# A change to a kernel

A Trainium2 kernel in Tile for eight cores. Each change is traced through the code before it is run; then its result is given, and at the end why.

## The inputs

From the reference program:

~~~python
kernel_name = 'mk_conv_preact_d1_conv_nchw512_a931c7'
_drawn_inputs = setup_float32
def setup_float32(seed: int = 0):
    np.random.seed(seed)
    _w = jnp.asarray
    def _rec_inputs():
        import jax
        import jax.numpy as jnp
        _gk = jax.random.key(0)
        x = -7.109e-05 + 0.9999 * jax.random.normal(jax.random.fold_in(_gk, 1), (8, 512, 128, 128), jnp.float32)
        return x
    x = _rec_inputs()
    def _L0_conv_setup():
        import jax, jax.numpy as jnp
        import numpy as np
        GROUPS = 32
        C = 512
        CG = C // GROUPS
        B, H, W = (8, 128, 128)
        EPS = 1e-05
        def _gn(x, w, b):
            m = jnp.mean(x, axis=(2, 3), keepdims=True)
            v = jnp.mean((x - m) ** 2, axis=(2, 3), keepdims=True)
            xn = (x - m) * jax.lax.rsqrt(v + EPS)
            return xn * w[None, :, None, None] + b[None, :, None, None]
        def _conv1x1(x, w, b):
            return jnp.einsum('nchw,oc->nohw', x, w) + b[None, :, None, None]
        key = jax.random.key(0)
        ks = jax.random.split(key, 12)
        s = lambda k, shape: jax.random.normal(k, shape, dtype=jnp.float32) * 0.05
        return {'x': jax.random.normal(ks[0], (B, C, H, W), dtype=jnp.float32), 'w_cc': s(ks[1], (CG, 2 * CG)), 'b_cc': s(ks[2], (CG,)), 'gn1_w': jnp.ones((CG,), jnp.float32), 'gn1_b': jnp.zeros((CG,), jnp.float32), 'w_s1': s(ks[3], (CG, CG)), 'b_s1': s(ks[4], (CG,)), 'w_ph': s(ks[5], (CG, CG)), 'b_ph': s(ks[6], (CG,)), 'w_pw': s(ks[7], (CG, CG)), 'b_pw': s(ks[8], (CG,)), 'w_s3': s(ks[9], (CG, CG, 3, 3)), 'b_s3': s(ks[10], (CG,)), 'gn2_w': jnp.ones((CG,), jnp.float32), 'gn2_b': jnp.zeros((CG,), jnp.float32)}
    _L0_conv_all = _L0_conv_setup()
    _L0_conv_in = {k: v for k, v in _L0_conv_all.items() if k in ('w_cc', 'b_cc', 'gn1_w', 'gn1_b', 'w_s1', 'b_s1', 'w_ph', 'b_ph', 'w_pw', 'b_pw', 'w_s3', 'b_s3', 'gn2_w', 'gn2_b', )}
    del _L0_conv_all
    return {
        "x": x,
        "L0_conv_w_cc": _L0_conv_in["w_cc"],
        "L0_conv_b_cc": _L0_conv_in["b_cc"],
        "L0_conv_gn1_w": _L0_conv_in["gn1_w"],
        "L0_conv_gn1_b": _L0_conv_in["gn1_b"],
        "L0_conv_w_s1": _L0_conv_in["w_s1"],
        "L0_conv_b_s1": _L0_conv_in["b_s1"],
        "L0_conv_w_ph": _L0_conv_in["w_ph"],
        "L0_conv_b_ph": _L0_conv_in["b_ph"],
        "L0_conv_w_pw": _L0_conv_in["w_pw"],
        "L0_conv_b_pw": _L0_conv_in["b_pw"],
        "L0_conv_w_s3": _L0_conv_in["w_s3"],
        "L0_conv_b_s3": _L0_conv_in["b_s3"],
        "L0_conv_gn2_w": _L0_conv_in["gn2_w"],
        "L0_conv_gn2_b": _L0_conv_in["gn2_b"],
    }
def setup_float32(seed=0):
    import zlib
    import numpy as np
    out = dict(_drawn_inputs(seed))
    spreads = {'L0_conv_gn1_w': (1.0, 0.2),
     'L0_conv_gn1_b': (0.0, 0.8),
     'L0_conv_gn2_w': (1.0, 0.6),
     'L0_conv_gn2_b': (0.0, 0.8)}
    factors = {'L0_conv_w_s1': 22.983,
     'L0_conv_b_s1': 8.0,
     'L0_conv_w_ph': 8.0,
     'L0_conv_b_ph': 8.0,
     'L0_conv_w_pw': 8.0,
     'L0_conv_b_pw': 8.0,
     'L0_conv_b_s3': 64.0}
    for name, (base, spread) in spreads.items():
        noise = np.random.default_rng([zlib.crc32(name.encode()), seed]).standard_normal(out[name].shape)
        drawn = base * np.exp(spread * noise) if base else spread * noise
        out[name] = jnp.asarray(drawn.astype(out[name].dtype))
    for name, factor in factors.items():
        out[name] = (out[name] * factor).astype(out[name].dtype)
    return out
def setup_inputs():
    return {k: jnp.asarray(v).astype(jnp.bfloat16) for k, v in setup_float32(0).items()}
~~~

## The kernel

This version passes the check below.

~~~python
import numpy as np
from concourse import mybir
import concourse.bass as bass
from concourse.replica_groups import get_dma_mask_from_physical, logical_to_physical_core_id
BF = mybir.dt.bfloat16
F32 = mybir.dt.float32
ALU = mybir.AluOpType
ACTF = mybir.ActivationFunctionType
AX = mybir.AxisListType
STEPS = 35
ROOT = 11
SLOTS = 3
GROUPS = 256
NPIX = 16384
EPS = 1e-5
assert 7 * STEPS + ROOT == GROUPS
def input_shard_spec():
    return {}
def _low_bit(mask):
    return mask & -mask
def _tables():
    p = np.arange(128)
    rb, c = p // 16, p % 16
    same = (rb[:, None] == np.arange(8)[None, :]).astype(np.float32)
    dn = (rb[:, None] + 1 == np.arange(8)[None, :]).astype(np.float32)
    up = (rb[:, None] - 1 == np.arange(8)[None, :]).astype(np.float32)
    mask = np.concatenate([same, dn, up], 1)
    avg_all = np.full((128, 128), 1.0 / (128 * 2048), np.float32)
    avg_ch = (c[:, None] == c[None, :]).astype(np.float32) / 8.0
    rep = np.zeros((128, 128), np.float32)
    rep[:16] = (np.arange(16)[:, None] == c[None, :])
    return np.concatenate([mask, avg_all, avg_ch, rep], 1).astype(np.float32)
def kernel(tc, ins, outs):
    nc = tc.nc
    x, out = ins["x"], outs[0]
    xv = x[:, :, :, :].rearrange("b (g c) (s r q) w -> (b g) r c s (q w)", c=16, r=8, q=2)
    ov = out[:, :, :, :].rearrange("b (g c) (s r q) w -> (b g) r c s (q w)", c=16, r=8, q=2)
    pid_sp = nc.sync.partition_id()
    pid_act = nc.scalar.partition_id()
    sync_dep = mybir.DependencyInfo(mybir.DependencyClass.Sync, mybir.DependencyReason.DATA)
    tab = nc.inline_tensor(_tables(), "tab")
    from contextlib import ExitStack
    with ExitStack() as es:
        const = es.enter_context(tc.tile_pool(name="const", bufs=1))
        work = es.enter_context(tc.tile_pool(name="work", bufs=2))
        small = es.enter_context(tc.tile_pool(name="small", bufs=4))
        ypool = es.enter_context(tc.tile_pool(name="yp", bufs=3, space=bass.MemoryType.PSUM))
        ppool = es.enter_context(tc.tile_pool(name="pp", bufs=1, space=bass.MemoryType.PSUM))
        qpool = es.enter_context(tc.tile_pool(name="pq", bufs=1, space=bass.MemoryType.PSUM))
        NX = 9
        xts = [const.tile([128, 16, 128], BF, name=f"xt{i}") for i in range(NX)]
        def load(k):
            xt = xts[k % NX]
            src = xv[bass.ds((pid_act * STEPS + (ROOT - 1 - k + GROUPS)) % GROUPS, 1)]
            nc.scalar.dma_start(out=xt[:].rearrange("p (s q) w -> p s (q w)", q=2), in_=src.rearrange("g r c s f -> (g r) c s f"),
                                **({"cond": (pid_act != 0)} if k >= ROOT else {}))
        def flat(t):
            return t[:].rearrange("p h w -> p (h w)")
        def mat(ap):
            return ap.rearrange("p r o -> p (r o)")
        load(0)
        warmup = const.tile([128, 512], BF, name="warmup")
        nc.vector.memset(warmup[:], 0.0)
        def param(n):
            return ins["L0_conv_" + n]
        wT = const.tile([16, 2, 16], BF, name="wT")
        nc.sync.dma_start(out=wT[:, 0], in_=param("w_ph")[:, :].rearrange("o j -> j o"))
        nc.sync.dma_start(out=wT[:, 1], in_=param("w_pw")[:, :].rearrange("o j -> j o"))
        w1 = const.tile([16, 16], BF, name="w1")
        nc.gpsimd.dma_start(out=w1[:], in_=param("w_s1")[:, :])
        b1 = const.tile([16, 1], BF, name="b1")
        nc.gpsimd.dma_start(out=b1[:], in_=param("b_s1")[:].rearrange("(c o) -> c o", o=1))
        vb = const.tile([128, 5], BF, name="vb")
        for i, n in enumerate(["b_ph", "b_pw", "gn1_b", "gn2_w", "gn2_b"]):
            nc.gpsimd.dma_start(out=vb[:, i:i + 1], in_=param(n)[:].rearrange("(r c o) -> r c o", r=1, o=1).to_broadcast([8, 16, 1]))
        w3c = const.tile([16, 16, 9], BF, name="w3c")
        nc.sync.dma_start(out=w3c[:], in_=param("w_s3")[:, :, :, :].rearrange("o c a b -> c o (a b)"))
        T = const.tile([128, 24 + 3 * 128], F32, name="T")
        nc.sync.dma_start(out=T[:], in_=tab[:, :])
        mask, avg_all, avg_ch = T[:, 0:24], T[:, 24:152], T[:, 152:280]
        w3b = const.tile([128, 16, 9], BF, name="w3b")
        rep = const.tile([16, 128], BF, name="rep")
        mhalf = const.tile([128, 1], F32, name="mhalf")
        nc.vector.memset(mhalf[:], -0.5)
        epst = const.tile([128, 2], F32, name="epst")
        nc.vector.memset(epst[:, 0:1], 0.0)
        nc.vector.memset(epst[:, 1:2], EPS)
        warm = const.tile([128, 1], F32, name="warm")
        nc.scalar.activation(warm[:], mhalf[:], ACTF.Sigmoid)
        load(1)
        w1r = const.tile([16, 8, 16], BF, name="w1r")
        wTr = const.tile([16, 2, 8, 16], BF, name="wTr")
        comp = const.tile([128, 34], F32, name="comp")
        vec = const.tile([128, 5], F32, name="vec")
        whc = const.tile([128, 32], F32, name="whc")
        wh = const.tile([128, 8, 16], BF, name="wh")
        ww = const.tile([128, 8, 16], BF, name="ww")
        pb = const.tile([128, 2], F32, name="pb")
        cw = const.tile([128, 1], F32, name="cw")
        gn2w, gn2b = vec[:, 3:4], vec[:, 4:5]
        def gate_weights_mm():
            nc.vector.tensor_copy(w1r[:], w1[:].rearrange("k (r c) -> k r c", r=1).to_broadcast([16, 8, 16]))
            nc.vector.tensor_copy(wTr[:], wT[:].rearrange("k s (r o) -> k s r o", r=1).to_broadcast([16, 2, 8, 16]))
            pc = qpool.tile([128, 512], F32, name="pq")
            nc.tensor.matmul(pc[:, 0:32], mat(w1r[:]), wT[:].rearrange("k s o -> k (s o)"), start=True, stop=True)
            for s in range(2):
                nc.tensor.matmul(pc[:, 32 + s:33 + s], mat(wTr[:, s]), b1[:], start=True, stop=True)
            nc.vector.tensor_copy(rep[:], T[0:16, 280:408])
            nc.tensor.matmul(pc[:, 64:208], rep[:], w3c[:].rearrange("c o t -> c (o t)"), start=True, stop=True)
            return pc
        def gate_weights(pc):
            nc.vector.tensor_copy(comp[:], pc[:, 0:34])
            nc.vector.tensor_scalar(whc[:], comp[:, 0:32], 1.0 / 128, None, ALU.mult)
            nc.vector.tensor_copy(ww[:], whc[:, 16:32].rearrange("p (r o) -> p r o", r=1).to_broadcast([128, 8, 16]))
            same3 = mask[:, 0:8].rearrange("p (r o) -> p r o", o=1).to_broadcast([128, 8, 16])
            nc.vector.tensor_tensor(wh[:], whc[:, 0:16].rearrange("p (r o) -> p r o", r=1).to_broadcast([128, 8, 16]), same3, ALU.mult)
        def biases():
            nc.vector.tensor_copy(vec[:], vb[:])
            nc.vector.tensor_tensor(pb[:], comp[:, 32:34], vec[:, 0:2], ALU.add)
        def channel_weight():
            nc.scalar.activation(cw[:], vec[:, 2:3], ACTF.Sigmoid)
        wown = const.tile([128, 3, 8, 16], BF, name="wown")
        wadj = [const.tile([128, 3, 8, 16], BF, name=f"wadj{q}") for q in range(2)]
        wcor = [const.tile([128, 3, 2, 16], BF, name=f"wcor{q}") for q in range(2)]
        t1 = [const.tile([128, 3, 8, 16], F32, name=f"t1{q}") for q in range(2)]
        t2 = [const.tile([128, 3, 8, 16], F32, name=f"t2{q}") for q in range(2)]
        def taps(a, n):
            return w3b[:, :, 3 * a:3 * a + 3].rearrange("p (r o) b -> p b r o", r=1).to_broadcast([128, 3, n, 16])
        def band(i):
            return mask[:, 8 * i:8 * i + 8].rearrange("p (b r o) -> p b r o", b=1, o=1).to_broadcast([128, 3, 8, 16])
        def conv_weights(pc):
            nc.vector.tensor_copy(w3b[:].rearrange("p o t -> p (o t)"), pc[:, 64:208])
            nc.vector.tensor_tensor(wown[:], taps(1, 8), band(0), ALU.mult)
        def conv_weights_adjacent(eng, q):
            eng.tensor_tensor(t1[q][:], taps(2 - 2 * q, 8), band(0), ALU.mult)
            eng.tensor_tensor(t2[q][:], taps(2 * q, 8), band(1 + q), ALU.mult)
            eng.tensor_tensor(wadj[q][:], t1[q][:], t2[q][:], ALU.add)
            eng.memset(wcor[q][:], 0.0)
            eng.tensor_tensor(wcor[q][:, :, q:q + 1, :], taps(2 * q, 1),
                              mask[:, 7 - 7 * q:8 - 7 * q].rearrange("p (b r o) -> p b r o", b=1, r=1).to_broadcast([128, 3, 1, 16]), ALU.mult)
        def warm_pe(n):
            y = ypool.tile([128, 2, 4, 128], F32, name="y")
            for _ in range(n):
                nc.tensor.matmul(y[:, 0], warmup[:, 0:128], warmup[:], start=True, stop=True)
        NSX = 2
        sxs = [const.tile([128, 16, 132], BF, name=f"sx{i}") for i in range(NSX)]
        for t in sxs:
            nc.vector.memset(t[:, :, 0:2], 0.0)
            nc.vector.memset(t[:, :, 130:132], 0.0)
        slots = [[const.tile([128, 2048], BF, name=f"slot{i}_{r}") for r in range(7)] for i in range(SLOTS)]
        all_slots = [t[:] for s in slots for t in s]
        cc = es.enter_context(tc.collective(replica_groups=[list(range(8))], shared_outs=all_slots, sems=SLOTS * 8 + 1))
        recv = [cc.sems[7 * i:7 * i + 7] for i in range(SLOTS)]
        cred = cc.sems[7 * SLOTS:8 * SLOTS]
        sig = cc.sems[8 * SLOTS]
        stores = []
        def pairs(ap):
            return ap.rearrange("p (s q) w -> p q s w", q=2)
        def store(i, tile_ap):
            d = nc.sync.dma_start(out=ov[i], in_=tile_ap.rearrange("p (s f) -> p s f", s=8), cond=(pid_sp == 0))
            if len(stores) >= 4:
                tc.add_manual_dep(d.ins, stores[-4].ins.name, sync_dep, reason="keep the queues short for the signals")
            stores.append(d)
        class Group:
            def __init__(self, k):
                self.x = xts[k % NX]
        live = [Group(k) for k in range(STEPS)]
        def halve(k):
            g = live[k]
            g.h1 = work.tile([128, 16, 64], F32, name="h1")
            (nc.gpsimd if k else nc.vector).tensor_tensor(g.h1[:], g.x[:, :, 0:64], g.x[:, :, 64:128], ALU.add)
        def square(k):
            g = live[k]
            g.st = small.tile([128, 2], F32, name="st")
            junk = work.tile([128, 2048], BF, name="junk", bufs=1)
            nc.scalar.activation(junk[:], flat(g.x), ACTF.Square, accum_out=g.st[:, 1:2])
        def rowsum(k):
            g = live[k]
            g.rows = small.tile([128, 16], F32, name="rows")
            nc.vector.tensor_reduce(g.rows[:], g.h1[:], AX.X, ALU.add)
            nc.vector.tensor_reduce(g.st[:, 0:1], g.rows[:], AX.X, ALU.add)
        def stats_mm(k, pp):
            g = live[k]
            g.pp = pp
            nc.tensor.matmul(pp[:, 144:146], avg_all, g.st[:], start=True, stop=True)
        def stats_var(k):
            g = live[k]
            g.me = small.tile([128, 2], F32, name="me")
            nc.vector.tensor_tensor(g.me[:], g.pp[:, 144:146], epst[:], ALU.add)
            var = small.tile([128, 1], F32, name="var")
            nc.vector.scalar_tensor_tensor(var[:], g.me[:, 0:1], g.me[:, 0:1], g.me[:, 1:2], ALU.mult, ALU.subtract, reverse1=True)
            g.rs = small.tile([128, 1], F32, name="rs")
            nc.gpsimd.tensor_tensor(g.rs[:], var[:], mhalf[:], ALU.pow)
            g.m128 = small.tile([128, 1], F32, name="m128")
            nc.vector.tensor_scalar(g.m128[:], g.me[:, 0:1], 128.0, None, ALU.mult)
        def normalise(k):
            g = live[k]
            g.xn = work.tile([128, 16, 128], BF, name="xn", bufs=3)
            nc.vector.tensor_scalar(flat(g.xn), flat(g.x), g.me[:, 0:1], g.rs[:], ALU.subtract, ALU.mult)
        def normalise_rows(k):
            g = live[k]
            g.rowsn = small.tile([128, 16], BF, name="rowsn")
            nc.vector.tensor_scalar(g.rowsn[:], g.rows[:], g.m128[:], g.rs[:], ALU.subtract, ALU.mult)
        def gate_mm(k, pp):
            g = live[k]
            g.pg = pp
            for j in range(16):
                nc.tensor.matmul(pp[:, 0:128], mat(ww[:]), g.xn[:, j, :], start=(j == 0), stop=(j == 15))
            nc.tensor.matmul(pp[:, 128:144], mat(wh[:]), g.rowsn[:], start=True, stop=True)
        def gates(k):
            g = live[k]
            g.pw = small.tile([128, 128], BF, name="pw")
            nc.scalar.activation(g.pw[:], g.pg[:, 0:128], ACTF.Sigmoid, bias=pb[:, 1:2])
            g.ph = small.tile([128, 16, 2], BF, name="ph")
            nc.scalar.activation(g.ph[:], g.pg[:, 128:144].rearrange("p (h t) -> p h t", t=1).to_broadcast([128, 16, 2]),
                                 ACTF.Sigmoid, bias=pb[:, 0:1])
        def gate_w(k, r=slice(0, 16)):
            g = live[k]
            if r.start == 0:
                g.sx1 = work.tile([128, 16, 128], BF, name="sx1")
            n = r.stop - r.start
            nc.vector.tensor_tensor(g.sx1[:, r, :], g.xn[:, r, :], g.pw[:].rearrange("p (r w) -> p r w", r=1).to_broadcast([128, n, 128]), ALU.mult)
        def gate_h(k, r=slice(0, 16)):
            g = live[k]
            g.sx = sxs[k % NSX]
            n = r.stop - r.start
            nc.vector.tensor_tensor(g.sx[:, r, 2:130].rearrange("p h (w t) -> p h w t", t=2),
                                    g.sx1[:, r, :].rearrange("p h (w t) -> p h w t", t=2),
                                    g.ph[:, r, :].rearrange("p h (w t) -> p h w t", w=1).to_broadcast([128, n, 64, 2]), ALU.mult)
        def weigh(k):
            g = live[k]
            g.xc = work.tile([128, 16, 128], BF, name="xc")
            nc.scalar.activation(flat(g.xc), flat(g.xn), ACTF.Identity, scale=cw[:])
        def mains(k, h):
            g = live[k]
            if h == 0:
                g.y = []
                g.bst = small.tile([128, 4, 6], F32, name="bst")
            y = ypool.tile([128, 2, 4, 128], F32, name="y")
            g.y.append(y)
            src = pairs(g.sx[:, 8 * h:8 * h + 8, :])
            for i in range(2):
                for q in range(2):
                    p, W = (1 - q, wadj[q]) if i else (q, wown)
                    for b in range(3):
                        nc.tensor.matmul(y[:, q], mat(W[:, b]), src[:, p, :, 1 + b:129 + b], start=(i == 0 and b == 0), stop=(i == 1 and b == 2))
                        yield
        def corners(k, h):
            g = live[k]
            y = g.y[h]
            src = pairs(g.sx[:])
            for b in range(3):
                for q in range(2):
                    lo, hi = (max(4 * h, 1), 4 * h + 4) if q == 0 else (4 * h, min(4 * h + 4, 7))
                    d = 2 * q - 1
                    K = slice(96, 128) if q == 0 else slice(0, 32)
                    M = slice(0, 32) if q == 0 else slice(96, 128)
                    nc.tensor.matmul(y[M, q, lo - 4 * h:hi - 4 * h, :], wcor[q][K, b].rearrange("p r o -> p (r o)"),
                                     src[K, 1 - q, lo + d:hi + d, 1 + b:129 + b], start=False, stop=True, skip_group_check=True)
        def conv_stats(k, h):
            g = live[k]
            for q in range(2):
                nc.vector.bn_stats(g.bst[:, 2 * h + q, :], g.y[h][:, q].rearrange("p s w -> p (s w)"))
        def conv_aggr(k):
            g = live[k]
            g.mv = small.tile([128, 2], F32, name="mv")
            nc.vector.bn_aggr(g.mv[:], g.bst[:].rearrange("p a b -> p (a b)"))
            nc.vector.scalar_tensor_tensor(g.mv[:, 1:2], g.mv[:, 0:1], g.mv[:, 0:1], g.mv[:, 1:2], ALU.mult, ALU.add)
        def conv_mm(k):
            g = live[k]
            g.pq = qpool.tile([128, 512], F32, name="pq")
            nc.tensor.matmul(g.pq[:, 0:2], avg_ch, g.mv[:], start=True, stop=True)
        def conv_scale(k):
            g = live[k]
            me2 = small.tile([128, 2], F32, name="me2")
            nc.vector.tensor_tensor(me2[:], g.pq[:, 0:2], epst[:], ALU.add)
            var2 = small.tile([128, 1], F32, name="var2")
            nc.vector.scalar_tensor_tensor(var2[:], me2[:, 0:1], me2[:, 0:1], me2[:, 1:2], ALU.mult, ALU.subtract, reverse1=True)
            rs2 = small.tile([128, 1], F32, name="rs2")
            nc.gpsimd.tensor_tensor(rs2[:], var2[:], mhalf[:], ALU.pow)
            g.me2, g.rs2 = me2, rs2
        def conv_shift(k):
            g = live[k]
            g.a2 = small.tile([128, 1], F32, name="a2")
            nc.vector.tensor_scalar(g.a2[:], g.rs2[:], gn2w, None, ALU.mult)
            g.b2 = small.tile([128, 1], F32, name="b2")
            nc.vector.scalar_tensor_tensor(g.b2[:], g.me2[:, 0:1], g.a2[:], gn2b, ALU.mult, ALU.subtract, reverse1=True)
        def spatial(k, h):
            g = live[k]
            if h == 0:
                g.s = work.tile([128, 16, 128], BF, name="s")
                g.res = work.tile([128, 2048], BF, name="res", bufs=3)
            nc.scalar.activation(pairs(g.s[:, 8 * h:8 * h + 8, :]), g.y[h][:], ACTF.Sigmoid, bias=g.b2[:], scale=g.a2[:])
        def product(k, h):
            g = live[k]
            r = slice(8 * h, 8 * h + 8)
            nc.vector.tensor_tensor(g.s[:, r, :], g.s[:, r, :], g.xc[:, r, :], ALU.mult)
        def residual(k, h):
            g = live[k]
            r, f = slice(8 * h, 8 * h + 8), slice(1024 * h, 1024 * h + 1024)
            (nc.gpsimd if k else nc.vector).tensor_tensor(g.res[:, f], flat(g.s)[:, f], flat(g.x)[:, f], ALU.add)
        def send(k):
            g = live[k]
            res = g.res
            sk = slots[k % SLOTS]
            for arm in tc.SwitchCoreId([mybir.EngineType.Pool], n=128):
                rank = arm.logical % 8
                root = arm.logical - rank
                rp = logical_to_physical_core_id(root)
                if rank:
                    if k >= SLOTS:
                        cc.wait_inc(cred[k % SLOTS], 1, block_collective=True)
                    cc.remote_dma(sk[rank - 1][:], res[:], remote_sem=recv[k % SLOTS][rank - 1], pid=rp % 8,
                                  routing_id=arm.pa.rid, dma_engine_mask=get_dma_mask_from_physical(int(arm), rp))
                else:
                    peers = [logical_to_physical_core_id(root + r) for r in range(1, 8)]
                    if k == 0:
                        cc.wait_entry_barrier(synchronizes=all_slots)
                    if k >= SLOTS:
                        for i, p in enumerate(peers):
                            cc.remote_sem_update(cred[k % SLOTS], pid=p % 8, routing_id=arm.pa.rid,
                                                 dma_engine_mask=_low_bit(get_dma_mask_from_physical(rp, p)),
                                                 release=[sk[i][:]], local_sem=sig)
                        cc.wait_inc(sig, 7, block_collective=True)
                    for i, p in enumerate(peers):
                        cc.wait_inc(recv[k % SLOTS][i], get_dma_mask_from_physical(p, rp).bit_count(), acquire=[sk[i][:]])
            if k < ROOT:
                store(ROOT - 1 - k, res[:])
            for r in range(7):
                store((r + 1) * STEPS + ROOT - 1 - k, sk[r][:])
        lo, hi, both = slice(0, 8), slice(8, 16), slice(0, 16)
        def step(k):
            def on(f, j, *args):
                if 0 <= j < STEPS:
                    f(j, *args)
            on(conv_stats, k - 1, 1)
            on(normalise_rows, k + 1)
            on(conv_aggr, k - 1)
            on(normalise, k + 1)
            on(weigh, k)
            on(square, k + 2)
            if NX - 2 <= k + 6 < STEPS:
                load(k + 6)
            m0 = mains(k, 0) if k < STEPS else iter(())
            for _ in range(8):
                next(m0, None)
            on(conv_mm, k - 1)
            for _ in m0:
                pass
            on(conv_scale, k - 1)
            on(rowsum, k + 2)
            on(conv_shift, k - 1)
            on(corners, k, 0)
            on(conv_stats, k, 0)
            pp = ppool.tile([128, 512], F32, name="pp") if k + 1 < STEPS else None
            on(gate_mm, k + 1, pp)
            on(stats_mm, k + 2, pp)
            on(spatial, k - 1, 0)
            on(gates, k + 1)
            on(spatial, k - 1, 1)
            on(halve, k + 3)
            on(product, k - 1, 0)
            if k == 1:
                on(residual, k - 1, 0)
                on(product, k - 1, 1)
                on(residual, k - 1, 1)
                on(send, k - 1)
            on(stats_var, k + 2)
            if k > 1:
                on(residual, k - 1, 0)
            on(gate_w, k + 1)
            on(gate_h, k + 1)
            if k < STEPS:
                for _ in mains(k, 1):
                    pass
            on(corners, k, 1)
            if k > 1:
                on(product, k - 1, 1)
                on(residual, k - 1, 1)
                on(send, k - 1)
        def fill():
            warm_pe(7)
            pc = gate_weights_mm()
            warm_pe(3)
            halve(0)
            square(0)
            halve(1)
            square(1)
            rowsum(0)
            pp = ppool.tile([128, 512], F32, name="pp")
            stats_mm(0, pp)
            warm_pe(3)
            gate_weights(pc)
            stats_var(0)
            conv_weights(pc)
            conv_weights_adjacent(nc.gpsimd, 0)
            conv_weights_adjacent(nc.gpsimd, 1)
            normalise(0)
            normalise_rows(0)
            biases()
            pp = ppool.tile([128, 512], F32, name="pp")
            gate_mm(0, pp)
            gates(0)
            channel_weight()
            rowsum(1)
            stats_mm(1, pp)
            warm_pe(3)
            square(2)
            gate_w(0, lo)
            gate_h(0, lo)
            gate_w(0, hi)
            gate_h(0, hi)
            for _ in mains(0, 0):
                pass
            corners(0, 0)
            stats_var(1)
            normalise(1)
            normalise_rows(1)
            weigh(0)
            halve(2)
            m1 = mains(0, 1)
            for _ in range(6):
                next(m1)
            pp = ppool.tile([128, 512], F32, name="pp")
            gate_mm(1, pp)
            for _ in m1:
                pass
            conv_stats(0, 0)
            gates(1)
            rowsum(2)
            stats_mm(2, pp)
            corners(0, 1)
            gate_w(1)
            gate_h(1)
            stats_var(2)
            halve(3)
        for k in range(2, NX - 2):
            load(k)
        E = mybir.EngineType
        with tc.manual_schedule(engines={E.PE, E.DVE, E.Activation, E.Pool}):
            fill()
            for k in range(1, STEPS + 1):
                step(k)
~~~

## The check

Each version is built for the chip and then run in the instruction-level simulator with its race detector on. The run must end, and the outputs must be finite and agree with the reference within bounds. A version can fail by a data race, a semaphore race, a deadlock, NaN or inf, wrong values, a read of memory that it has not written, or a refusal by the build. The simulator fills memory that was never written with NaN and refuses most reads of bytes that still belong to an earlier tile. Tile gives a tile its slot at its first write; tiles of one tag take their slots in the order in which the code first writes them, while other ready work may be reordered; a deadlock over slots is found when the kernel is built.

## Change 1, to the kernel above

~~~diff
--- before.py
+++ after.py
@@ -9,7 +9,7 @@
 AX = mybir.AxisListType
 STEPS = 35
 ROOT = 11
-SLOTS = 3
+SLOTS = 4
 GROUPS = 256
 NPIX = 16384
 EPS = 1e-5
@@ -47,7 +47,7 @@
         ypool = es.enter_context(tc.tile_pool(name="yp", bufs=3, space=bass.MemoryType.PSUM))
         ppool = es.enter_context(tc.tile_pool(name="pp", bufs=1, space=bass.MemoryType.PSUM))
         qpool = es.enter_context(tc.tile_pool(name="pq", bufs=1, space=bass.MemoryType.PSUM))
-        NX = 9
+        NX = 7
         xts = [const.tile([128, 16, 128], BF, name=f"xt{i}") for i in range(NX)]
         def load(k):
             xt = xts[k % NX]
@@ -122,8 +122,8 @@
         wown = const.tile([128, 3, 8, 16], BF, name="wown")
         wadj = [const.tile([128, 3, 8, 16], BF, name=f"wadj{q}") for q in range(2)]
         wcor = [const.tile([128, 3, 2, 16], BF, name=f"wcor{q}") for q in range(2)]
-        t1 = [const.tile([128, 3, 8, 16], F32, name=f"t1{q}") for q in range(2)]
-        t2 = [const.tile([128, 3, 8, 16], F32, name=f"t2{q}") for q in range(2)]
+        t1 = [const.tile([128, 3, 8, 16], BF, name=f"t1{q}") for q in range(2)]
+        t2 = [const.tile([128, 3, 8, 16], BF, name=f"t2{q}") for q in range(2)]
         def taps(a, n):
             return w3b[:, :, 3 * a:3 * a + 3].rearrange("p (r o) b -> p b r o", r=1).to_broadcast([128, 3, n, 16])
         def band(i):
@@ -167,7 +167,7 @@
         live = [Group(k) for k in range(STEPS)]
         def halve(k):
             g = live[k]
-            g.h1 = work.tile([128, 16, 64], F32, name="h1")
+            g.h1 = work.tile([128, 16, 64], F32, name="h1", bufs=1)
             (nc.gpsimd if k else nc.vector).tensor_tensor(g.h1[:], g.x[:, :, 0:64], g.x[:, :, 64:128], ALU.add)
         def square(k):
             g = live[k]
@@ -195,7 +195,7 @@
             nc.vector.tensor_scalar(g.m128[:], g.me[:, 0:1], 128.0, None, ALU.mult)
         def normalise(k):
             g = live[k]
-            g.xn = work.tile([128, 16, 128], BF, name="xn", bufs=3)
+            g.xn = work.tile([128, 16, 128], BF, name="xn")
             nc.vector.tensor_scalar(flat(g.xn), flat(g.x), g.me[:, 0:1], g.rs[:], ALU.subtract, ALU.mult)
         def normalise_rows(k):
             g = live[k]
@@ -217,7 +217,7 @@
         def gate_w(k, r=slice(0, 16)):
             g = live[k]
             if r.start == 0:
-                g.sx1 = work.tile([128, 16, 128], BF, name="sx1")
+                g.sx1 = work.tile([128, 16, 128], BF, name="sx1", bufs=1)
             n = r.stop - r.start
             nc.vector.tensor_tensor(g.sx1[:, r, :], g.xn[:, r, :], g.pw[:].rearrange("p (r w) -> p r w", r=1).to_broadcast([128, n, 128]), ALU.mult)
         def gate_h(k, r=slice(0, 16)):
@@ -289,7 +289,7 @@
             g = live[k]
             if h == 0:
                 g.s = work.tile([128, 16, 128], BF, name="s")
-                g.res = work.tile([128, 2048], BF, name="res", bufs=3)
+                g.res = work.tile([128, 2048], BF, name="res")
             nc.scalar.activation(pairs(g.s[:, 8 * h:8 * h + 8, :]), g.y[h][:], ACTF.Sigmoid, bias=g.b2[:], scale=g.a2[:])
         def product(k, h):
             g = live[k]
@@ -316,11 +316,14 @@
                     peers = [logical_to_physical_core_id(root + r) for r in range(1, 8)]
                     if k == 0:
                         cc.wait_entry_barrier(synchronizes=all_slots)
+                    if k > SLOTS:
+                        cc.wait_inc(sig, 7, block_collective=True)
                     if k >= SLOTS:
                         for i, p in enumerate(peers):
                             cc.remote_sem_update(cred[k % SLOTS], pid=p % 8, routing_id=arm.pa.rid,
                                                  dma_engine_mask=_low_bit(get_dma_mask_from_physical(rp, p)),
                                                  release=[sk[i][:]], local_sem=sig)
+                    if k == STEPS - 1:
                         cc.wait_inc(sig, 7, block_collective=True)
                     for i, p in enumerate(peers):
                         cc.wait_inc(recv[k % SLOTS][i], get_dma_mask_from_physical(p, rp).bit_count(), acquire=[sk[i][:]])
~~~

### Trace

1. The hunks, in the diff's order.
- `SLOTS = 3` becomes 4: receive tiles go from 21 to 28, `sems=SLOTS * 8 + 1` from 25 to 33, and `recv`, `cred`, `sig` and `k % SLOTS` move.
- `NX = 9` becomes 7: the `xts` ring, `k % NX`, `range(2, NX - 2)` and the test `NX - 2 <= k + 6`.
- `t1`, `t2` go from F32 to BF.
- `h1` gets `bufs=1`, `xn` drops from 3 to 2, `sx1` from 2 to 1, `res` from 3 to 2.
- The root's wait on `sig` moves to the next round, with one extra wait at `k == STEPS - 1`.

2. Semaphore indices with `SLOTS = 4`. `recv[i]` is `cc.sems[7*i:7*i+7]`, covering 0 to 27. `cred` is 28 to 31 and `sig` is 32. The count is 33, so the last index exists and none overlap.

3. Does `sig` balance? Updates go out for k = 4 to 34, which is 31 rounds of 7, or 217. Waits run at k = 5 to 34 (30 rounds) plus one at k = 34, also 217. At k = 5 the wait for 7 stands ahead of that round's updates, so only round 4's seven increments are outstanding and only they can meet it. At k = 34 the first wait takes round 33's and the second takes round 34's. No wait can be met by increments of two rounds.

4. Are credits and receives still paired? A peer's first credit wait is at k = 4, on `cred[0]`, and the root sends that credit with `release=[sk[i][:]]`, after the slot's store for k = 0. The credit for k = 8 needs the store for k = 4, which needs the receive for k = 4, which the peer sends only after taking its earlier credit. So each `cred` entry holds at most one. The delayed `sig` wait precedes the root's sends and depends on updates already issued, so no cycle appears.

5. Space, in bytes per partition, small tiles rounded to 32.
- Old const: `xts` 36864, slots 86016, `sxs` 8448, `t1` and `t2` 6144, `warmup` 1024, the remaining constants 7072, in all 145568.
- Old `work`: `h1` 8192, `junk` 4096, `xn` 12288, `sx1` 8192, `xc` 8192, `s` 8192, `res` 12288, in all 61440.
- `small`: 864 times 4 bufs, 3456.
- The old total is 210464.
- The change adds 28672 and takes away 8192 (`xts`), 3072 (`t1`, `t2`) and 4 times 4096 (pool tags), a net +1024.
- The new total is 211488. The Trainium skill's SBUF page gives about 208 KiB usable, so about 1,300 remain. It fits on this count, though the margin is thin.

6. `t1`, `t2` in BF. `band(0)` and `band(1 + q)` are 0/1 masks on different row bands, so each element of the sum has at most one nonzero term, itself a bf16 value from `w3b`. The rounding loses nothing. The operands are SBUF tiles on Pool, which is legal.

7. `h1` with one buffer. In `fill`, `halve(1)` stands before `rowsum(0)`. `halve(1)` is on Pool and must wait for `rowsum(0)` on the vector engine. That engine's next work after `halve(0)` is `rowsum(0)`, which needs nothing from Pool. So Pool waits and the wait ends, provided the manual schedule orders each engine separately; the printed lines do not show the builder's order across engines. In `step`, `rowsum(k + 2)` precedes `halve(k + 3)`, and nothing waits backwards.

8. `xn` with two buffers: `normalise(k + 1)` takes the slot of group k-1, whose readers `gate_mm`, `gate_w` and `weigh` were all written by the end of step k-1. `sx1` with one: `gate_h(k)` precedes `gate_w(k + 1)` on the same engine. `res` with two: `residual(k - 1, 0)` takes the slot of group k-3, whose `send` was in step k-2. All three close on program order plus the tile release.

9. The x ring. Which groups are loaded? Explicit calls are `load(0)`, `load(1)`, then `for k in range(2, NX - 2): load(k)`. With `NX = 9` that was 2 to 6, and step 1 loaded 7, so nothing was skipped. With `NX = 7` the range is 2, 3, 4. In step 1 the test is `5 <= 7`, and the call is `load(k + 6)`, `load(7)`. Step 2 loads 8, step 3 loads 9. The call's offset is still the literal 6. Does any other line load 5 or 6? None does: `load` appears only in these places.

10. Who reads group 5? `Group(5).x` is `xts[5]`. `on(halve, k + 3)` in step 2 is `halve(5)`, on Pool, reading `g.x[:, :, 0:64]` and `g.x[:, :, 64:128]`. Writers of `xts[5]`: groups 5, 12, 19, 26, 33. Group 5 is never loaded, and `load(12)` comes in step 6. So `halve(5)` reads a tile with no write before it. `square(5)` and `normalise(5)` follow in steps 3 and 4. `xts[6]` has the same fault: `halve(6)` in step 3, first writer `load(13)` in step 7. This holds on all eight cores, since the loads are missing from the program and not merely late.

11. Does the ring also overwrite too early? `load(k + 6)` writes slot `(k + 6) % 7`, which is `(k - 1) % 7`. In step 1 `load(7)` writes `xts[0]`, and `residual(0, 0)`, written later in the same step, reads `flat(g.x)` of group 0. By the traced order the residual sees group 7's data. In step 20 `load(26)` writes `xts[5]`, while `residual(19, h)` later reads `xts[5]`. The last is step 28, `load(34)` into slot 6 ahead of `residual(27, h)`. With nine slots the target was group k-3, already finished. On core 0 `cond` skips loads from k = 11, so its overwritten groups are fewer. These are finite wrong values: Tile orders the residual after the load, so no race is involved.

12. Which is met first? The wrong residual of group 0 occurs in step 1 but shows only when outputs are compared. The read of `xts[5]` in step 2 touches bytes never written and stops the run before any comparison. It is certain on every schedule, because no load of group 5 exists. A builder refusal of a read of an unwritten tile is possible, and the printed lines do not show one. The slot handshake and space count raise no certain fault. The forecast is a failure by reading memory that was never written, at `halve(5)`.

Verdict before the run: it reads memory that it has not written, or goes out of bounds (chance of passing: 3 in 100).

### Result

The version read memory that it had not written, or went out of bounds.

~~~text
concourse.bass_interp.WorkerFailure: Worker process crashed during simulation: 6 (exit code 1)
Worker 6 raised RuntimeError: Attempt to read data for sbuf tensor xt5_121 (id: 11) accessed memory that's uninitialized
~~~

## Trying a fix

Step 10 found this fault: `xt5_121` is its `xts[5]`, and worker 6 is one of its eight cores. A repair must load groups 5 and 6 and also remove step 11's overwrite; a look-ahead of 5 does both while keeping the seven-slot ring.

~~~diff
--- before.py
+++ after.py
@@ -343,6 +343,6 @@
             on(weigh, k)
             on(square, k + 2)
-            if NX - 2 <= k + 6 < STEPS:
-                load(k + 6)
+            if NX - 1 <= k + 5 < STEPS:
+                load(k + 5)
             m0 = mains(k, 0) if k < STEPS else iter(())
             for _ in range(8):
@@ -438,5 +438,5 @@
             stats_var(2)
             halve(3)
-        for k in range(2, NX - 2):
+        for k in range(2, NX - 1):
             load(k)
         E = mybir.EngineType
~~~

The range now loads groups 2 to 5, and steps 1 to 29 load 6 to 34, so no group is skipped. `load(k + 5)` takes the slot of group k-2, whose residuals end in step k-1. Space is unchanged. A load may wait longer for its slot, yet only for earlier work. The remaining risk is a fault in the untested `sig` handshake or single-buffer tags, which the first read hid; their traced orders close, so passing is likely. Chance of passing: 89 in 100.

The patched version passed the check.

The run confirms that the patched version passes the whole check, which is no run on a chip. The patch cures the fault: all groups are loaded, and `load(k + 5)` comes after the residuals of group k-2. It keeps every hunk of the change and gives up one step of look-ahead in the loop. No run tested the overwrite of step 11 or any hunk alone, and the code shows no other place to mend.

## Why change 1 failed

A tile must be written before its first reader, so a ring's prefill and its loop must together load every group, without a gap. The rule comes from the kernel's code: the prefill's end and the loop's first load were tied to `NX`, but the call's offset was the literal 6. Before the change, nine slots made the two meet: the prefill reached group 6 and step 1 loaded 7.

A chip would be harmed too (not run): by the code, groups 5 and 6 would be computed from whatever SBUF held or from another group's data.

The trace in hindsight. The forecast before the first run was right, and by the real cause. Step 9 decided it by listing every `load` call; step 10 carried it to the first reader. The recount agrees: 210464 before, 211488 after, about 1,300 left, and 217 for `sig` on both sides.

Step 7 left the builder's order across engines open. The patched version keeps the single `h1`, the two-buffer `xn` and `res`, the single `sx1` and the four slots, and it passed, which settles those doubts and the space for build and simulator.

Step 11's second fault, the overwrite of group k-1 before its residual, follows from the code, but no run shows it. The patched version lacks it, since its look-ahead is one step shorter.

To carry over. When a prefetch ring changes its length, list the groups that the prefill and the loop load and check that none is skipped. Then check that the loop's load offset, taken modulo the new length, lands on a slot whose last reader stands earlier.
